# A change to a kernel

A Trainium2 kernel in Tile. Each change is traced through the code before it is run; then its result is given, and at the end why.

## The inputs

From the reference program:

~~~python
kernel_name = 'mk_adaln_d1_jaxref_r8_7fcaa9'
~~~

The reference program's inputs, by name, type and shape:

~~~text
L0_attn_x: float32 [8, 256, 256]
L0_attn_W_qkv: float32 [8192, 256]
L0_attn_W_z: float32 [4096, 256]
L0_attn_W_b: float32 [32, 256]
L0_attn_W_a: float32 [32, 256]
L0_attn_conv_w: float32 [8192, 4]
L0_attn_dt_bias: float32 [32]
L0_attn_A_log: float32 [32]
L0_attn_norm_w: float32 [128]
L0_attn_W_out: float32 [256, 4096]
L0_ffn_w_gate: float32 [256, 1024]
L0_ffn_w_up: float32 [256, 1024]
L0_ffn_w_down: float32 [1024, 256]
L0_c: float32 [8, 256]
L0_wmod: float32 [256, 1536]
~~~

## The kernel

This version passes the check below. Parts that the changes do not touch are left out, as marked.

~~~python
from contextlib import ExitStack
import numpy as np
import concourse.bacc as bacc
import concourse.bass as bass
import concourse.tile as tile
from concourse import mybir
from concourse._compat import with_exitstack
from concourse.bass_utils import run_bass_kernel_spmd
F32 = mybir.dt.float32
AF = mybir.ActivationFunctionType
ALU = mybir.AluOpType
AX = mybir.AxisListType
PSUM = bass.MemoryType.PSUM
DRAM = bass.MemoryType.DRAM
P = 128
LN_EPS = 1e-5
RMS_EPS = 1e-6
L2_EPS2 = 1e-24
MIN_LOG_DECAY = -110.0
KC = 4
Q = 32
NQ = P // Q
GH = 4
PE1 = P + 1
def constant_table():
    i = np.arange(P)
    t, s = i[:, None], i[None, :]
    parts = {
        "identx": t == np.arange(-1, P)[None, :],
        "upto": t <= s,
        "before": t < s,
    }
    where, at = {}, 0
    for name, a in parts.items():
        where[name] = (at, at + a.shape[1])
        at += a.shape[1]
    return np.concatenate([a.astype(np.float32) for a in parts.values()], axis=1), where
@with_exitstack
def adaln_block(
# ... lines 40 to 49 left out
    a_log: bass.AP,
    norm_w: bass.AP,
    w_gate: bass.AP,
    w_up: bass.AP,
    w_down: bass.AP,
    table: bass.AP,
    out: bass.AP,
    where: dict,
):
    nc = tc.nc
    NT, C = x.shape
    CC = C // P
    B = c_t.shape[2]
    T = NT // B
    NCH = T // P
    NTILE = NT // P
    NK = w_heads.shape[0]
    NV = 2 * NK
    NS = 2 * NCH
    NBP = B // 2
    FF = w_gate.shape[1]
    FC = FF // P
    WI = 2 * 640
    assert C == 256 and T == 256 and B % 2 == 0 and NK % GH == 0
    keep = ctx.enter_context(tc.tile_pool(name="keep", bufs=1))
    small = ctx.enter_context(tc.tile_pool(name="small", bufs=4))
    dram = ctx.enter_context(tc.tile_pool(name="dram", bufs=2, space=DRAM))
    ps_in = ctx.enter_context(tc.tile_pool(name="ps_in", bufs=2, space=PSUM))
    ps_inv = ctx.enter_context(tc.tile_pool(name="ps_inv", bufs=3, space=PSUM))
    ps_mix = ctx.enter_context(tc.tile_pool(name="ps_mix", bufs=3, space=PSUM))
    def bank(pool, shape, name):
        return pool.tile(shape, F32, tag=pool.name, name=name)
    consts = keep.tile([P, table.shape[1]], F32, name="consts")
# ... lines 83 to 85 left out
    ident = identx[:, 1:PE1]
    halves = keep.tile([P, 16], F32, name="halves")
    nc.vector.memset(halves, 0.5)
    minus_halves = keep.tile([P, 16], F32, name="minus_halves")
    nc.vector.memset(minus_halves, -0.5)
    def rsqrt(out, in_):
        n = in_.shape[1]
        nc.gpsimd.tensor_tensor(out=out, in0=in_, in1=minus_halves[:, :n], op=ALU.pow)
    x_v = x.rearrange("(n p) c -> p n c", p=P)
    sc_t = keep.tile([P, CC, B], F32, name="sc_t")
    nc.scalar.dma_start(out=sc_t, in_=c_t)
    wmod_v = wmod.rearrange("(k p) (m c) -> p k m c", p=P, m=6)
    conv_sb = keep.tile([P, NK, 4, KC], F32, name="conv_sb")
    nc.scalar.dma_start(out=conv_sb, in_=conv_w)
    norm = keep.tile([P, 1], F32, name="norm")
    nc.scalar.dma_start(out=norm, in_=norm_w)
    nc.scalar.activation(sc_t, sc_t, AF.Silu)
    mod_t = keep.tile([P, 4, CC, B], F32, name="mod_t")
    beta = keep.tile([P, NTILE, NV], F32, name="beta")
    g_in = keep.tile([P, B, NV], F32, name="g_in")
    g_ex = keep.tile([P, B, NV], F32, name="g_ex")
    h_dram = [dram.tile([P, CC, 2 * T], F32, name=f"h_dram{i}", bufs=1) for i in range(NBP)]
    d_dram = dram.tile([NK, B, NCH, 2, PE1], F32, name="d_dram", bufs=1)
    y_dram = [dram.tile([P, 2 * NCH, C], F32, name=f"y_dram{i}", bufs=1) for i in range(NBP)]
    def normed(pool, src, n, tag):
        stats = small.tile([P, n, 6], F32, tag=f"stats{tag}", name=f"stats{tag}")
        mv = small.tile([P, n, 2], F32, tag=f"mv{tag}", name=f"mv{tag}")
        for i in range(n):
            nc.vector.bn_stats(stats[:, i, :], src[:, i, :])
            nc.vector.bn_aggr(mv[:, i, :], stats[:, i, :])
        rstd = small.tile([P, n], F32, tag=f"rstd{tag}", name=f"rstd{tag}")
        nc.vector.tensor_scalar_add(rstd, mv[:, :, 1], LN_EPS)
        rsqrt(rstd, rstd)
        xn = pool.tile([P, n, C], F32, tag=f"xn{tag}", name=f"xn{tag}")
        for i in range(n):
            nc.vector.tensor_scalar(
                xn[:, i, :], src[:, i, :], mv[:, i, 0:1], rstd[:, i : i + 1], ALU.subtract, ALU.mult
            )
        return xn
    def modulated(xn, b, dst, m):
        ps = bank(ps_mix, [P, CC, NCH, P], "ps_h")
        for k in range(CC):
            for i in range(NCH):
                nc.tensor.transpose(ps[:, k, i, :], xn[:, i, k * P : (k + 1) * P], ident)
        for k in range(CC):
            nc.scalar.activation(
                dst[:, k, :],
                ps[:, k].rearrange("p i t -> p (i t)"),
                AF.Identity,
                bias=mod_t[:, m, k, b : b + 1],
                scale=mod_t[:, m + 1, k, b : b + 1],
            )
    with tc.tile_pool(name="start", bufs=2) as start:
        x_sb = start.tile([P, NTILE, C], F32, name="x_sb", bufs=1)
        for b in range(B):
            nc.sync.dma_start(out=x_sb[:, 2 * b : 2 * b + 2, :], in_=x_v[:, 2 * b : 2 * b + 2, :])
        h_t = start.tile([P, CC, NT], F32, name="h_t", bufs=1)
        log_d = start.tile([P, NTILE, NV], F32, name="log_d", bufs=1)
        wmod_ss = start.tile([P, CC, 4, C], F32, name="wmod_ss", bufs=1)
# ... lines 145 to 147 left out
        wba = start.tile([P, CC, 2 * NV], F32, name="wba", bufs=1)
        nc.scalar.dma_start(out=wba, in_=w_ba)
        bias_bc = start.tile([P, NV], F32, name="bias_bc", bufs=1)
        nc.scalar.dma_start(out=bias_bc, in_=dt_bias.partition_broadcast(P))
        rate = start.tile([P, NV], F32, name="rate", bufs=1)
# ... lines 153 to 167 left out
        for b in range(B):
            xn = normed(start, x_sb[:, 2 * b : 2 * b + 2, :], NCH, "a")
            modulated(xn, b, h_t[:, :, b * T : (b + 1) * T], 0)
            if b % 2:
                nc.sync.dma_start(out=h_dram[b // 2], in_=h_t[:, :, (b - 1) * T : (b + 1) * T])
        b_pre = start.tile([P, NTILE, NV], F32, name="b_pre", bufs=1)
        a_pre = start.tile([P, NTILE, NV], F32, name="a_pre", bufs=1)
# ... lines 175 to 196 left out
        y = start.tile([P, NTILE, NV], F32, name="sp_y", bufs=1)
        w = start.tile([P, NTILE, NV], F32, name="sp_w", bufs=1)
        r = start.tile([P, NTILE, NV], F32, name="sp_r", bufs=1)
        nc.scalar.activation(y, a_pre, AF.Abs)
        nc.scalar.activation(y, y, AF.Exp, scale=-1.0)
# ... lines 202 to 217 left out
        ld_odd = start.tile([P, B, NV], F32, name="ld_odd", bufs=1)
        nc.vector.tensor_copy(ld_odd, ld2)
        for mask, dst in (("upto", g_in), ("before", g_ex)):
# ... lines 221 to 230 left out
        dec = start.tile([P, NTILE, NV], F32, name="dec", bufs=1)
        nc.scalar.activation(dec, log_d, AF.Exp)
        nc.vector.memset(dec[0:1], 0.0)
        d_rows = start.tile([NV, NTILE, PE1], F32, name="d_rows", bufs=1)
# ... lines 235 to 244 left out
    with ExitStack() as scope:
        rec_pool = scope.enter_context(tc.tile_pool(name="rec", bufs=6))
        two = scope.enter_context(tc.tile_pool(name="two", bufs=2))
        single = scope.enter_context(tc.tile_pool(name="single", bufs=1))
        mixp = scope.enter_context(tc.tile_pool(name="mixp", bufs=4))
        t_inv = [single.tile([P, 2 * NS, P], F32, name=f"t_inv{i}") for i in range(2)]
        x_even = single.tile([P, 2 * NS, 2 * Q], F32, name="x_even")
        y_odd = single.tile([P, 2 * NS, Q], F32, name="y_odd")
        x_top = single.tile([2 * Q, 2 * NS, 2 * Q], F32, name="x_top")
        w_low = single.tile([P, 2 * NS, P], F32, name="w_low")
        for t in (*t_inv, x_even, y_odd, x_top, w_low):
            nc.gpsimd.memset(t, 0.0)
        def convolved(dst, ps, taps):
            nc.scalar.activation(dst, ps, AF.Copy, scale=taps[:, KC - 1 : KC])
            late = mixp.tile([P, 2, T], F32, tag="late", name="late", bufs=2)
            nc.scalar.activation(
                late[:, :, KC - 1 :], ps[:, :, : T - KC + 1], AF.Copy, scale=taps[:, 0:1]
            )
            for d in range(1, KC - 1):
                nc.vector.scalar_tensor_tensor(
                    out=dst[:, :, d:],
                    in0=ps[:, :, : T - d],
                    scalar=taps[:, KC - 1 - d : KC - d],
                    in1=dst[:, :, d:],
                    op0=ALU.mult,
                    op1=ALU.add,
                )
            nc.gpsimd.tensor_tensor(
                out=dst[:, :, KC - 1 :], in0=dst[:, :, KC - 1 :], in1=late[:, :, KC - 1 :], op=ALU.add
            )
        def projected(w, h_bp, name):
            ps = bank(ps_in, [P, 2, T], name)
            for k in range(CC):
                nc.tensor.matmul(
                    ps.rearrange("p b t -> p (b t)"),
                    lhsT=w[k],
                    rhs=h_bp[:, k, :],
                    start=(k == 0),
                    stop=(k == CC - 1),
                )
            return ps
        def norms2(src, name):
            n2 = small.tile([P, 2, NCH], F32, tag=name, name=name)
# ... lines 288 to 291 left out
            for i in range(2):
                for n in range(NCH):
                    junk = mixp.tile([P, P], F32, tag="junk", name="junk", bufs=2)
# ... lines 295 to 299 left out
        def stage_a(kh, bp, hp, wk, h_bp, scr):
            rec = {"kh": kh, "bp": bp, "hp": hp, "h": h_bp}
            dbc = two.tile([P, 2, NS * PE1], F32, tag="dbc", name="dbc")
            nc.sync.dma_start(
# ... lines 304 to 308 left out
            k_t = rec_pool.tile([P, 2, T], F32, tag="k_t", name="k_t")
# ... lines 310 to 314 left out
            nk = small.tile([P, 2 * NCH], F32, tag="nk", name="nk", bufs=7)
# ... lines 316 to 318 left out
            rk2 = small.tile([P, 2 * NCH], F32, tag="rk2", name="rk2")
            nc.vector.reciprocal(rk2, n2f)
            bk = small.tile([P, 2 * NCH, 2], F32, tag="bk", name="bk")
# ... lines 322 to 327 left out
            diag = single.tile([P, 2 * NS, PE1], F32, tag="diag", name="diag")
# ... lines 329 to 335 left out
            e = rec_pool.tile([P, 2, NS, PE1], F32, tag="e", name="e")
# ... lines 337 to 351 left out
            a_t = rec_pool.tile([P, 2, NS, P], F32, tag="a_t", name="a_t")
# ... lines 353 to 367 left out
        def stage_b(scr, scr_x, scr_y):
            blk = single.tile([P, Q, Q], F32, tag="blk", name="blk")
            nc.sync.dma_start(out=blk, in_=scr)
            xb = single.tile([P, Q, Q], F32, tag="xb", name="xb")
# ... lines 372 to 374 left out
            for j in range(1, Q - 1):
                m = Q - 1 - j
                tmp = single.tile([P, m, j], F32, tag="tmp", name="tmp", bufs=2)
# ... lines 378 to 391 left out
        def prepare(kh, bp, h_bp, wh):
            cv = two.tile([P, 3, 2, T], F32, tag="cv", name="cv")
# ... lines 394 to 398 left out
            gz = two.tile([P, 2, NCH, 2, P], F32, tag="gz", name="gz")
# ... lines 400 to 412 left out
            eps_q = small.tile([P, 2 * NCH], F32, tag="eps_q", name="eps_q")
            nc.vector.tensor_scalar_mul(eps_q, n2.rearrange("p i n -> p (i n)"), RMS_EPS)
            return cv, gz, eps_q
        def levels(rec, scr_x, scr_y, tt):
# ... lines 417 to 419 left out
            for q in range(NQ):
                rows, cols = slice(q * Q, (q + 1) * Q), slice(q * Q, (q + 1) * Q)
                nc.sync.dma_start(out=tt[rows, :, cols], in_=yv[hp, q])
                if q % 2:
                    nc.sync.dma_start(out=y_odd[rows], in_=yv[hp, q])
                else:
                    half = slice(q * Q // 2, q * Q // 2 + Q)
                    nc.sync.dma_start(out=x_even[rows, :, half], in_=xv[hp, q])
                if q < 2:
                    nc.sync.dma_start(out=x_top[rows, :, cols], in_=xv[hp, q])
            a_f = rec["a"].rearrange("p i s t -> p (i s) t")
            NP = 2 * NS
            ps = bank(ps_inv, [P, NP, 2 * Q], "ps_w")
            for s in range(NP):
                nc.tensor.matmul(ps[:, s, :], lhsT=a_f[:, s, :], rhs=x_even[:, s, :], start=True, stop=True)
            nc.vector.tensor_copy(w_low[Q : 2 * Q, :, 0:Q], ps[Q : 2 * Q, :, 0:Q])
            nc.scalar.copy(w_low[3 * Q :, :, 2 * Q : 3 * Q], ps[3 * Q :, :, Q : 2 * Q])
            yield
            ps = bank(ps_inv, [P, NP, Q], "ps_t")
            for s in range(NP):
                nc.tensor.matmul(ps[:, s, :], lhsT=w_low[:, s, :], rhs=y_odd[:, s, :], start=True, stop=True)
            nc.vector.tensor_scalar_mul(tt[0:Q, :, Q : 2 * Q], ps[0:Q], -1.0)
            nc.scalar.activation(tt[2 * Q : 3 * Q, :, 3 * Q :], ps[2 * Q : 3 * Q], AF.Copy, scale=-1.0)
            low = mixp.tile([Q, NP, Q], F32, tag="low", name="low", bufs=1)
# ... lines 444 to 450 left out
            for s in range(NP):
                nc.tensor.matmul(
                    ps[:, s, :], lhsT=a_f[0 : 2 * Q, s, :], rhs=x_top[:, s, :], start=True, stop=True
                )
            w2 = single.tile([P, NP, 2 * Q], F32, tag="w2", name="w2")
            nc.scalar.copy(w2[2 * Q :], ps[2 * Q :])
            yield
            ps = bank(ps_inv, [2 * Q, NP, 2 * Q], "ps_t2")
            for s in range(NP):
                nc.tensor.matmul(
                    ps[:, s, :],
                    lhsT=w2[2 * Q :, s, :],
# ... lines 463 to 468 left out
        def attend(rec, i, cv, gz, eps_q, tt, og_t):
# ... lines 470 to 480 left out
            vn = two.tile([P, NCH, 2, P], F32, tag="vn", name="vn")
# ... lines 482 to 493 left out
            aq = two.tile([P, NCH, 2, P], F32, tag="aq", name="aq")
# ... lines 495 to 500 left out
            cross = two.tile([P, 2, 2, P], F32, tag="cross", name="cross")
# ... lines 502 to 507 left out
            u0 = two.tile([P, 2, P], F32, tag="u", name="u0")
            nc.scalar.copy(u0, ps_u)
            yield
            o = two.tile([P, NCH, 2, P], F32, tag="o", name="o")
# ... lines 512 to 517 left out
            rr = two.tile([P, 2, P], F32, tag="rr", name="rr")
# ... lines 519 to 538 left out
            u1 = two.tile([P, 2, P], F32, tag="u", name="u1")
# ... lines 540 to 545 left out
            ss = small.tile([P, NCH, 2], F32, tag="ss", name="ss")
            for n in range(NCH):
                for h in range(2):
                    junk = mixp.tile([P, P], F32, tag="junk", name="junk", bufs=2)
# ... lines 550 to 560 left out
            rs = small.tile([P, NS], F32, tag="rs", name="rs")
            rsqrt(rs, ss.rearrange("p n h -> p (n h)"))
            gate = gz[:, i]
            nc.gpsimd.tensor_tensor(
                out=gate,
                in0=gate,
                in1=rs.rearrange("p (n h) -> p n h", h=2)[:, :, :, None].to_broadcast([P, NCH, 2, P]),
                op=ALU.mult,
            )
            og = mixp.tile([P, NCH, 2, P], F32, tag="og", name="og", bufs=2)
            nc.vector.tensor_tensor(out=og, in0=o, in1=gate, op=ALU.mult)
# ... lines 572 to 576 left out
            nc.scalar.activation(og_t, ps_g, AF.Copy, scale=norm)
        def shares(ya, first, og_p, wo):
            for i in range(2):
                ps_y = bank(ps_mix, [P, NCH, C], "ps_y")
# ... lines 581 to 596 left out
        def tokens(bp):
            if bp not in h_now:
                h_now[bp] = two.tile([P, CC, 2 * T], F32, tag="h_bp", name=f"h_bp{bp}")
                nc.sync.dma_start(out=h_now[bp], in_=h_dram[bp])
            return h_now[bp]
        groups = [(bp, k0) for bp in range(NBP) for k0 in range(0, NK, GH)]
        def ahead(g, recs, scratch):
            bp, k0 = groups[g]
            scr = dram.tile([P, Q, Q], F32, tag="scr", name="scr")
            scr_x = dram.tile([P, Q, Q], F32, tag="scr_x", name="scr_x")
            scr_y = dram.tile([P, Q, Q], F32, tag="scr_y", name="scr_y")
            scratch[:] = scr_x, scr_y
            h_bp = tokens(bp)
            wk = two.tile([P, GH, CC, P], F32, tag="wk", name="wk")
            nc.scalar.dma_start(out=wk, in_=w_keys[k0 // GH])
            for hp in range(GH):
                for rec in stage_a(k0 + hp, bp, hp, wk, h_bp, scr):
                    if not recs or recs[-1] is not rec:
                        recs.append(rec)
                    yield 3.0
            for _ in stage_b(scr, scr_x, scr_y):
                yield 1.0
        def all_of(gen):
            for _ in gen:
                pass
# ... lines 622 to 624 left out
        ya = og_p = wo = None
        waiting = iter(())
        for g, (bp, k0) in enumerate(groups):
            if k0 == 0:
                ya = two.tile([P, 2 * NCH, C], F32, tag="ya", name="ya")
# ... lines 630 to 632 left out
            for hp in range(GH):
                rec = recs[hp]
                wh = two.tile([P, WI], F32, tag="wh", name="wh")
# ... lines 636 to 639 left out
                if hp % 2 == 0:
                    turns.append(waiting)
                    og_p = two.tile([P, 2, 2, NCH, 2, P], F32, tag="og_p", name="og_p", bufs=1)
                    wo = two.tile([P, 2, 2, C], F32, tag="wo", name="wo", bufs=1)
# ... lines 644 to 648 left out
                    )
                    waiting = shares(ya, k0 + hp == 0, og_p, wo)
                second = [attend(rec, i, *shared, tt, og_p[:, hp % 2, i]) for i in range(2)]
                while turns or second:
# ... lines 653 to 661 left out
            all_of(background)
            if k0 + GH == NK:
                all_of(waiting)
                nc.sync.dma_start(out=y_dram[bp], in_=ya)
            recs, scratch = next_recs, next_scratch
    wpool = ctx.enter_context(tc.tile_pool(name="weights", bufs=1))
    wmod_gates = wpool.tile([P, CC, 2, C], F32, name="wmod_gates")
    for k in range(CC):
        nc.scalar.dma_start(out=wmod_gates[:, k], in_=wmod_v[:, k, 2:6:3, :])
    wg = wpool.tile([P, CC, FF], F32, name="wg")
    nc.sync.dma_start(out=wg, in_=w_gate.rearrange("(k p) f -> p k f", p=P))
    wu = wpool.tile([P, CC, FF], F32, name="wu")
    nc.scalar.dma_start(out=wu, in_=w_up.rearrange("(k p) f -> p k f", p=P))
    wd = wpool.tile([P, FC, C], F32, name="wd")
    nc.sync.dma_start(out=wd, in_=w_down.rearrange("(k p) c -> p k c", p=P))
    fp = ctx.enter_context(tc.tile_pool(name="ffn", bufs=2))
    out_v = out.rearrange("(n p) c -> p n c", p=P)
    for b in range(B):
        sc_b = fp.tile([P, CC, P], F32, tag="sc_b", name="sc_b")
        nc.vector.tensor_copy(sc_b, sc_t[:, :, b : b + 1].to_broadcast([P, CC, P]))
        ps = bank(ps_mix, [P, 2, C], "ps_gate")
        for k in range(CC):
            nc.tensor.matmul(
                ps.rearrange("p m c -> p (m c)"),
                lhsT=sc_b[:, k, :],
                rhs=wmod_gates[:, k].rearrange("p m c -> p (m c)"),
                start=(k == 0),
                stop=(k == CC - 1),
            )
        gab = fp.tile([P, 2, C], F32, tag="gab", name="gab")
        sgn = fp.tile([P, 2, C], F32, tag="sgn", name="sgn")
        nc.scalar.activation(gab, ps, AF.Abs)
        nc.vector.tensor_scalar_max(gab, gab, 0.25)
        nc.vector.tensor_scalar(sgn, ps, 0.0, 2.0, ALU.is_ge, ALU.mult)
        nc.vector.scalar_tensor_tensor(
            out=gab, in0=sgn, scalar=-1.0, in1=gab, op0=ALU.add, op1=ALU.mult
        )
        y_b = fp.tile([P, NCH, C], F32, tag="y_b", name="y_b")
        nc.sync.dma_start(out=y_b, in_=y_dram[b // 2][:, b % 2 * NCH : (b % 2 + 1) * NCH, :])
        x_b = fp.tile([P, NCH, C], F32, tag="x_b", name="x_b")
        nc.scalar.dma_start(out=x_b, in_=x_v[:, 2 * b : 2 * b + 2, :])
        x1 = fp.tile([P, NCH, C], F32, tag="x1", name="x1")
        nc.vector.tensor_tensor(
            out=x1, in0=y_b, in1=gab[:, 0:1, :].to_broadcast([P, NCH, C]), op=ALU.mult
        )
        nc.vector.tensor_tensor(out=x1, in0=x1, in1=x_b, op=ALU.add)
        xn = normed(fp, x1, NCH, "b")
        h2 = fp.tile([P, CC, T], F32, tag="h2", name="h2")
        modulated(xn, b, h2, 2)
        for n in range(NCH):
            hid = fp.tile([P, FF], F32, tag="hid", name="hid")
            for f0 in range(0, FF, 512):
                pair = []
                for wt, pool in ((wg, ps_in), (wu, ps_inv)):
                    ps = bank(pool, [P, 512], "ps_ff")
                    for k in range(CC):
                        nc.tensor.matmul(
                            ps,
                            lhsT=h2[:, k, n * P : (n + 1) * P],
                            rhs=wt[:, k, f0 : f0 + 512],
                            start=(k == 0),
                            stop=(k == CC - 1),
                        )
                    pair.append(ps)
                nc.scalar.activation(hid[:, f0 : f0 + 512], pair[0], AF.Silu)
                nc.vector.tensor_tensor(
                    out=hid[:, f0 : f0 + 512], in0=hid[:, f0 : f0 + 512], in1=pair[1], op=ALU.mult
                )
            mag = fp.tile([P, FF // 4, 4], F32, tag="mag", name="mag")
            nc.scalar.activation(mag.rearrange("p g i -> p (g i)"), hid, AF.Abs)
            c1 = fp.tile([P, FF // 4, 3], F32, tag="c1", name="c1")
            c2 = fp.tile([P, FF // 4, 2], F32, tag="c2", name="c2")
            c3 = fp.tile([P, FF // 4, 1], F32, tag="c3", name="c3")
            for lag, cmp in ((1, c1), (2, c2), (3, c3)):
                nc.vector.tensor_tensor(
                    out=cmp, in0=mag[:, :, : 4 - lag], in1=mag[:, :, lag:], op=ALU.is_ge
                )
            d = fp.tile([P, FF // 4, 4], F32, tag="d", name="d")
            nc.vector.tensor_tensor(out=d[:, :, 0:1], in0=c1[:, :, 0:1], in1=c3, op=ALU.add)
            nc.vector.tensor_tensor(
                out=d[:, :, 1:3], in0=c1[:, :, 1:3], in1=c1[:, :, 0:2], op=ALU.subtract
            )
            nc.vector.scalar_tensor_tensor(
                out=d[:, :, 3:4], in0=c1[:, :, 2:3], scalar=-1.0, in1=c3, op0=ALU.mult, op1=ALU.subtract
            )
            nc.vector.tensor_tensor(out=d[:, :, 0:2], in0=d[:, :, 0:2], in1=c2, op=ALU.add)
            nc.vector.tensor_tensor(out=d[:, :, 2:4], in0=d[:, :, 2:4], in1=c2, op=ALU.subtract)
            hid_v = hid.rearrange("p (g i) -> p g i", i=4)
            hs = fp.tile([P, FF], F32, tag="hs", name="hs")
            hs_v = hs.rearrange("p (g i) -> p g i", i=4)
            for e in range(4):
                nc.vector.scalar_tensor_tensor(
                    out=hs_v[:, :, e],
                    in0=d[:, :, e],
                    scalar=1.5 - e,
                    in1=hid_v[:, :, e],
                    op0=ALU.is_ge,
                    op1=ALU.mult,
                )
            hs_t = fp.tile([P, FC, P], F32, tag="hs_t", name="hs_t")
            for f0 in range(0, FC, 4):
                ps = bank(ps_mix, [P, 4, P], "ps_ht")
                for f in range(4):
                    nc.tensor.transpose(ps[:, f, :], hs[:, (f0 + f) * P : (f0 + f + 1) * P], ident)
                nc.scalar.copy(hs_t[:, f0 : f0 + 4, :], ps)
            ps = bank(ps_mix, [P, C], "ps_out")
            for f in range(FC):
                nc.tensor.matmul(
                    ps, lhsT=hs_t[:, f, :], rhs=wd[:, f, :], start=(f == 0), stop=(f == FC - 1)
                )
            res = fp.tile([P, C], F32, tag="res", name="res")
            nc.vector.tensor_tensor(out=res, in0=gab[:, 1, :], in1=ps, op=ALU.mult)
            nc.vector.tensor_tensor(out=res, in0=res, in1=x1[:, n, :], op=ALU.add)
            nc.sync.dma_start(out=out_v[:, 2 * b + n, :], in_=res)
def by_partition(a):
    return a.reshape(-1, P, a.shape[1]).transpose(1, 0, 2)
def kernel(**inputs):
    get = {k: np.asarray(v) for k, v in inputs.items()}
    x = get["L0_attn_x"]
    B, T, C = x.shape
    conv_w = get["L0_attn_conv_w"]
    w_qkv, w_z = get["L0_attn_W_qkv"], get["L0_attn_W_z"]
    NV = get["L0_attn_W_b"].shape[0]
    NK = NV // 2
    def per_head(a):
        r = a.reshape(4 * NK, P, -1)
        return np.stack([r[NK : 2 * NK], r[:NK], r[2 * NK :: 2], r[2 * NK + 1 :: 2]], axis=1)
    by_head = per_head(w_qkv)
    w_k = by_head[:, 0].transpose(2, 0, 1).reshape(C // P, P, NK // GH, GH, P).transpose(2, 1, 3, 0, 4)
    rows = np.concatenate([by_head[:, 1:].reshape(NK, 3 * P, C), w_z.reshape(NK, 2 * P, C)], axis=1)
    w_in = rows.transpose(0, 2, 1).reshape(NK, C // P, P, 5 * P).transpose(0, 2, 1, 3)
    w_o = get["L0_attn_W_out"].T.reshape(NK, 2, P, C).transpose(0, 2, 1, 3)
    w_heads = np.concatenate([w_in.reshape(NK, P, -1), w_o.reshape(NK, P, -1)], axis=2)
    table, where = constant_table()
    arrays = {
        "x": x.reshape(B * T, C),
        "c_t": by_partition(get["L0_c"].T),
        "wmod": get["L0_wmod"],
        "w_keys": w_k,
        "w_heads": w_heads,
        "w_ba": by_partition(np.concatenate([get["L0_attn_W_b"], get["L0_attn_W_a"]], axis=0).T),
        "conv_w": per_head(conv_w).transpose(2, 0, 1, 3),
        "dt_bias": get["L0_attn_dt_bias"],
        "a_log": get["L0_attn_A_log"],
        "norm_w": get["L0_attn_norm_w"].reshape(P, 1),
        "w_gate": get["L0_ffn_w_gate"],
        "w_up": get["L0_ffn_w_up"],
        "w_down": get["L0_ffn_w_down"],
        "table": table,
    }
    nc = bacc.Bacc("TRN2", target_bir_lowering=False, num_devices=1)
    sent, args = {}, {}
    for name, a in arrays.items():
        a = np.ascontiguousarray(a)
        sent[f"in_{name}"] = a
        args[name] = nc.dram_tensor(f"in_{name}", a.shape, mybir.dt.from_np(a.dtype), kind="ExternalInput").ap()
    args["out"] = nc.dram_tensor("out_0", (B * T, C), F32, kind="ExternalOutput").ap()
    with tile.TileContext(nc, schedule_with_timeline_sim=True) as tc:
        adaln_block(tc, **args, where=where)
    r = run_bass_kernel_spmd(nc, [sent], core_ids=[0])
    return r.results[0]["out_0"].reshape(B, T, C)
~~~

## The check

Each version is built for the chip and then run in the instruction-level simulator with its race detector on. The run must end, and the outputs must be finite and agree with the reference within bounds. A version can fail by a data race, a semaphore race, a deadlock, NaN or inf, wrong values, a read of memory that it has not written, or a refusal by the build. The simulator fills memory that was never written with NaN and refuses most reads of bytes that still belong to an earlier tile. Tile gives a tile its slot at its first write; tiles of one tag take their slots in the order in which the code first writes them, while other ready work may be reordered; a deadlock over slots is found when the kernel is built.

## Change 1, to the kernel above

~~~diff
--- before.py
+++ after.py
@@ -49,8 +49,7 @@
     dt_bias: bass.AP,
     a_log: bass.AP,
     norm_w: bass.AP,
-    w_gate: bass.AP,
-    w_up: bass.AP,
+    w_ff: bass.AP,
     w_down: bass.AP,
     table: bass.AP,
     out: bass.AP,
@@ -67,8 +66,7 @@
     NV = 2 * NK
     NS = 2 * NCH
     NBP = B // 2
-    FF = w_gate.shape[1]
-    FC = FF // P
+    NG = w_ff.shape[0]
     WI = 2 * 640
     assert C == 256 and T == 256 and B % 2 == 0 and NK % GH == 0
     keep = ctx.enter_context(tc.tile_pool(name="keep", bufs=1))
@@ -104,9 +102,10 @@
     beta = keep.tile([P, NTILE, NV], F32, name="beta")
     g_in = keep.tile([P, B, NV], F32, name="g_in")
     g_ex = keep.tile([P, B, NV], F32, name="g_ex")
+    y_of = [keep.tile([P, 2 * NCH, C], F32, name=f"y{i}") for i in range(2)]
     h_dram = [dram.tile([P, CC, 2 * T], F32, name=f"h_dram{i}", bufs=1) for i in range(NBP)]
     d_dram = dram.tile([NK, B, NCH, 2, PE1], F32, name="d_dram", bufs=1)
-    y_dram = [dram.tile([P, 2 * NCH, C], F32, name=f"y_dram{i}", bufs=1) for i in range(NBP)]
+    gate_dram = dram.tile([B, 2, C], F32, name="gate_dram", bufs=1)
     def normed(pool, src, n, tag):
         stats = small.tile([P, n, 6], F32, tag=f"stats{tag}", name=f"stats{tag}")
         mv = small.tile([P, n, 2], F32, tag=f"mv{tag}", name=f"mv{tag}")
@@ -123,9 +122,10 @@
             )
         return xn
     def modulated(xn, b, dst, m):
-        ps = bank(ps_mix, [P, CC, NCH, P], "ps_h")
+        n = xn.shape[1]
+        ps = bank(ps_mix, [P, CC, n, P], "ps_h")
         for k in range(CC):
-            for i in range(NCH):
+            for i in range(n):
                 nc.tensor.transpose(ps[:, k, i, :], xn[:, i, k * P : (k + 1) * P], ident)
         for k in range(CC):
             nc.scalar.activation(
@@ -135,6 +135,96 @@
                 bias=mod_t[:, m, k, b : b + 1],
                 scale=mod_t[:, m + 1, k, b : b + 1],
             )
+    out_v = out.rearrange("(n p) c -> p n c", p=P)
+    def feed_forward(pool, b, n, y_all):
+        x1 = pool.tile([P, 1, C], F32, tag="x1", name="x1")
+        nc.sync.dma_start(out=x1, in_=x_v[:, NCH * b + n : NCH * b + n + 1, :])
+        gate = pool.tile([P, C], F32, tag="gate", name="gate")
+        nc.sync.dma_start(out=gate, in_=gate_dram[b, 0].partition_broadcast(P))
+        yield
+        yg = pool.tile([P, C], F32, tag="tokens", name="yg")
+        nc.vector.tensor_tensor(out=yg, in0=y_all[:, b % 2 * NCH + n, :], in1=gate, op=ALU.mult)
+        nc.vector.tensor_tensor(out=x1[:, 0, :], in0=x1[:, 0, :], in1=yg, op=ALU.add)
+        gate = pool.tile([P, C], F32, tag="gate", name="gate")
+        nc.sync.dma_start(out=gate, in_=gate_dram[b, 1].partition_broadcast(P))
+        xn = normed(pool, x1, 1, "b")
+        yield
+        h2 = pool.tile([P, CC, P], F32, tag="h2", name="h2")
+        modulated(xn, b, h2, 2)
+        yield
+        hid = pool.tile([P, NG, 4, P], F32, tag="hid", name="hid")
+        for j in range(NG):
+            pair = [bank(ps_inv, [P, 4, P], f"ps_ff{a}") for a in range(2)]
+            for i in range(0, 4, 2):
+                for a in range(2):
+                    w = pool.tile([P, CC, 2, P], F32, tag="w_ff", name="w_ff", bufs=3)
+                    nc.sync.dma_start(out=w, in_=w_ff[j, i // 2, a])
+                    for l in range(2):
+                        for k in range(CC):
+                            nc.tensor.matmul(
+                                pair[a][:, i + l, :],
+                                lhsT=w[:, k, l, :],
+                                rhs=h2[:, k, :],
+                                start=(k == 0),
+                                stop=(k == CC - 1),
+                            )
+                yield
+            hj = hid[:, j]
+            nc.scalar.activation(hj, pair[0], AF.Silu)
+            nc.vector.tensor_tensor(out=hj, in0=hj, in1=pair[1], op=ALU.mult)
+            mag = pool.tile([P, 4, P], F32, tag="mag", name="mag")
+            nc.scalar.activation(mag, hj, AF.Abs)
+            yield
+            c1 = pool.tile([P, 3, P], F32, tag="c1", name="c1")
+            c2 = pool.tile([P, 2, P], F32, tag="c2", name="c2")
+            c3 = pool.tile([P, 1, P], F32, tag="c3", name="c3")
+            for lag, cmp in ((1, c1), (2, c2), (3, c3)):
+                nc.vector.tensor_tensor(
+                    out=cmp, in0=mag[:, : 4 - lag], in1=mag[:, lag:], op=ALU.is_ge
+                )
+            yield
+            d = mag
+            nc.vector.tensor_tensor(out=d[:, 0:1], in0=c1[:, 0:1], in1=c3, op=ALU.add)
+            nc.vector.scalar_tensor_tensor(
+                out=d[:, 1:3], in0=c1[:, 1:3], scalar=1.0, in1=c1[:, 0:2], op0=ALU.add, op1=ALU.subtract
+            )
+            nc.vector.scalar_tensor_tensor(
+                out=d[:, 3:4], in0=c1[:, 2:3], scalar=-1.0, in1=c3, op0=ALU.mult, op1=ALU.subtract
+            )
+            nc.vector.tensor_tensor(out=d[:, 0:2], in0=d[:, 0:2], in1=c2, op=ALU.add)
+            nc.vector.scalar_tensor_tensor(
+                out=d[:, 2:4], in0=d[:, 2:4], scalar=1.0, in1=c2, op0=ALU.add, op1=ALU.subtract
+            )
+            yield
+            for i, m, least in ((0, 3, 1.5), (3, 1, -0.5)):
+                nc.vector.scalar_tensor_tensor(
+                    out=hj[:, i : i + m],
+                    in0=d[:, i : i + m],
+                    scalar=least,
+                    in1=hj[:, i : i + m],
+                    op0=ALU.is_ge,
+                    op1=ALU.mult,
+                )
+            yield
+        ps = bank(ps_inv, [P, C], "ps_out")
+        for j in range(NG):
+            for i in range(0, 4, 2):
+                w = pool.tile([P, 2, C], F32, tag="w_ff", name="w_dn", bufs=3)
+                nc.sync.dma_start(out=w, in_=w_down[j, i // 2])
+                for l in range(2):
+                    nc.tensor.matmul(
+                        ps,
+                        lhsT=hid[:, j, i + l, :],
+                        rhs=w[:, l, :],
+                        start=(j + i + l == 0),
+                        stop=(j == NG - 1 and i + l == 3),
+                    )
+        res = pool.tile([P, C], F32, tag="tokens", name="res")
+        nc.vector.tensor_tensor(out=res, in0=gate, in1=ps, op=ALU.mult)
+        nc.vector.tensor_tensor(out=res, in0=res, in1=x1[:, 0, :], op=ALU.add)
+        nc.sync.dma_start(out=out_v[:, NCH * b + n, :], in_=res)
+        yield
+    FEED_STEPS = 3 + 6 * NG + 1
     with tc.tile_pool(name="start", bufs=2) as start:
         x_sb = start.tile([P, NTILE, C], F32, name="x_sb", bufs=1)
         for b in range(B):
@@ -165,6 +255,27 @@
         nc.vector.tensor_copy(mod_t, ps_m)
         for m in (1, 3):
             nc.vector.tensor_scalar_add(mod_t[:, m], mod_t[:, m], 1.0)
+        wmod_gates = start.tile([P, CC, 2, C], F32, name="wmod_gates", bufs=1)
+        for k in range(CC):
+            nc.scalar.dma_start(out=wmod_gates[:, k], in_=wmod_v[:, k, 2:6:3, :])
+        ps = bank(ps_mix, [B, 2, C], "ps_gate")
+        for k in range(CC):
+            nc.tensor.matmul(
+                ps.rearrange("b m c -> b (m c)"),
+                lhsT=sc_t[:, k, :],
+                rhs=wmod_gates[:, k].rearrange("p m c -> p (m c)"),
+                start=(k == 0),
+                stop=(k == CC - 1),
+            )
+        gates = start.tile([B, 2, C], F32, name="gates", bufs=1)
+        sgn = start.tile([B, 2, C], F32, name="sgn", bufs=1)
+        nc.scalar.activation(gates, ps, AF.Abs)
+        nc.vector.tensor_scalar_max(gates, gates, 0.25)
+        nc.vector.tensor_scalar(sgn, ps, 0.0, 2.0, ALU.is_ge, ALU.mult)
+        nc.vector.scalar_tensor_tensor(
+            out=gates, in0=sgn, scalar=-1.0, in1=gates, op0=ALU.add, op1=ALU.mult
+        )
+        nc.sync.dma_start(out=gate_dram, in_=gates)
         for b in range(B):
             xn = normed(start, x_sb[:, 2 * b : 2 * b + 2, :], NCH, "a")
             modulated(xn, b, h_t[:, :, b * T : (b + 1) * T], 0)
@@ -244,23 +355,20 @@
             )
     with ExitStack() as scope:
         rec_pool = scope.enter_context(tc.tile_pool(name="rec", bufs=6))
+        feed_pool = scope.enter_context(tc.tile_pool(name="feed", bufs=1))
         two = scope.enter_context(tc.tile_pool(name="two", bufs=2))
         single = scope.enter_context(tc.tile_pool(name="single", bufs=1))
         mixp = scope.enter_context(tc.tile_pool(name="mixp", bufs=4))
         t_inv = [single.tile([P, 2 * NS, P], F32, name=f"t_inv{i}") for i in range(2)]
-        x_even = single.tile([P, 2 * NS, 2 * Q], F32, name="x_even")
-        y_odd = single.tile([P, 2 * NS, Q], F32, name="y_odd")
-        x_top = single.tile([2 * Q, 2 * NS, 2 * Q], F32, name="x_top")
-        w_low = single.tile([P, 2 * NS, P], F32, name="w_low")
-        for t in (*t_inv, x_even, y_odd, x_top, w_low):
+        a_sub = single.tile([2 * Q, 2 * NS, 2 * Q], F32, name="a_sub")
+        top_low = single.tile([P, 2 * NS, 2 * Q], F32, name="top_low")
+        x_top, w2 = top_low[0 : 2 * Q], top_low[2 * Q :]
+        w_odd = single.tile([2 * Q, 2 * NS, 2 * Q], F32, name="w_odd")
+        for t in (*t_inv, a_sub, top_low, w_odd):
             nc.gpsimd.memset(t, 0.0)
         def convolved(dst, ps, taps):
             nc.scalar.activation(dst, ps, AF.Copy, scale=taps[:, KC - 1 : KC])
-            late = mixp.tile([P, 2, T], F32, tag="late", name="late", bufs=2)
-            nc.scalar.activation(
-                late[:, :, KC - 1 :], ps[:, :, : T - KC + 1], AF.Copy, scale=taps[:, 0:1]
-            )
-            for d in range(1, KC - 1):
+            for d in range(1, KC):
                 nc.vector.scalar_tensor_tensor(
                     out=dst[:, :, d:],
                     in0=ps[:, :, : T - d],
@@ -269,9 +377,6 @@
                     op0=ALU.mult,
                     op1=ALU.add,
                 )
-            nc.gpsimd.tensor_tensor(
-                out=dst[:, :, KC - 1 :], in0=dst[:, :, KC - 1 :], in1=late[:, :, KC - 1 :], op=ALU.add
-            )
         def projected(w, h_bp, name):
             ps = bank(ps_in, [P, 2, T], name)
             for k in range(CC):
@@ -299,7 +404,7 @@
             return n2
         def stage_a(kh, bp, hp, wk, h_bp, scr):
             rec = {"kh": kh, "bp": bp, "hp": hp, "h": h_bp}
-            dbc = two.tile([P, 2, NS * PE1], F32, tag="dbc", name="dbc")
+            dbc = single.tile([P, 2, NS * PE1], F32, tag="dbc", name="dbc")
             nc.sync.dma_start(
                 out=dbc,
                 in_=d_dram[kh, 2 * bp : 2 * bp + 2]
@@ -349,7 +454,7 @@
                     kc = k_t[:, i, n * P : (n + 1) * P]
                     nc.tensor.matmul(ps[:, i * NCH + n, :], lhsT=kc, rhs=kc, start=True, stop=True)
             yield rec
-            a_t = rec_pool.tile([P, 2, NS, P], F32, tag="a_t", name="a_t")
+            a_t = rec_pool.tile([P, 2, NS, P], F32, tag="a_t", name="a_t", bufs=5)
             rec["a"] = a_t
             for i in range(2):
                 nc.vector.tensor_tensor(
@@ -417,29 +522,34 @@
             hp = rec["hp"]
             xv = scr_x.rearrange("(g s q) a b -> g q a s b", g=GH, q=NQ)
             yv = scr_y.rearrange("(g s q) a b -> g q a s b", g=GH, q=NQ)
+            a_f = rec["a"].rearrange("p i s t -> p (i s) t")
+            NP = 2 * NS
+            x_even = single.tile([2 * Q, 2 * NS, Q], F32, tag="x_even", name="x_even")
+            y_odd = single.tile([2 * Q, 2 * NS, Q], F32, tag="y_odd", name="y_odd")
             for q in range(NQ):
                 rows, cols = slice(q * Q, (q + 1) * Q), slice(q * Q, (q + 1) * Q)
                 nc.sync.dma_start(out=tt[rows, :, cols], in_=yv[hp, q])
+                half = slice(q // 2 * Q, (q // 2 + 1) * Q)
                 if q % 2:
-                    nc.sync.dma_start(out=y_odd[rows], in_=yv[hp, q])
+                    nc.sync.dma_start(out=y_odd[half], in_=yv[hp, q])
                 else:
-                    half = slice(q * Q // 2, q * Q // 2 + Q)
-                    nc.sync.dma_start(out=x_even[rows, :, half], in_=xv[hp, q])
+                    nc.sync.dma_start(
+                        out=a_sub[half, :, half], in_=a_f[rows, :, (q + 1) * Q : (q + 2) * Q]
+                    )
+                    nc.sync.dma_start(out=x_even[half], in_=xv[hp, q])
                 if q < 2:
                     nc.sync.dma_start(out=x_top[rows, :, cols], in_=xv[hp, q])
-            a_f = rec["a"].rearrange("p i s t -> p (i s) t")
-            NP = 2 * NS
-            ps = bank(ps_inv, [P, NP, 2 * Q], "ps_w")
+            ps = bank(ps_inv, [2 * Q, NP, Q], "ps_w")
             for s in range(NP):
-                nc.tensor.matmul(ps[:, s, :], lhsT=a_f[:, s, :], rhs=x_even[:, s, :], start=True, stop=True)
-            nc.vector.tensor_copy(w_low[Q : 2 * Q, :, 0:Q], ps[Q : 2 * Q, :, 0:Q])
-            nc.scalar.copy(w_low[3 * Q :, :, 2 * Q : 3 * Q], ps[3 * Q :, :, Q : 2 * Q])
-            yield
-            ps = bank(ps_inv, [P, NP, Q], "ps_t")
+                nc.tensor.matmul(ps[:, s, :], lhsT=a_sub[:, s, :], rhs=x_even[:, s, :], start=True, stop=True)
+            nc.vector.tensor_copy(w_odd[0:Q, :, 0:Q], ps[0:Q])
+            nc.scalar.copy(w_odd[Q:, :, Q:], ps[Q:])
+            yield
+            ps = bank(ps_inv, [2 * Q, NP, Q], "ps_t")
             for s in range(NP):
-                nc.tensor.matmul(ps[:, s, :], lhsT=w_low[:, s, :], rhs=y_odd[:, s, :], start=True, stop=True)
+                nc.tensor.matmul(ps[:, s, :], lhsT=w_odd[:, s, :], rhs=y_odd[:, s, :], start=True, stop=True)
             nc.vector.tensor_scalar_mul(tt[0:Q, :, Q : 2 * Q], ps[0:Q], -1.0)
-            nc.scalar.activation(tt[2 * Q : 3 * Q, :, 3 * Q :], ps[2 * Q : 3 * Q], AF.Copy, scale=-1.0)
+            nc.scalar.activation(tt[2 * Q : 3 * Q, :, 3 * Q :], ps[Q:], AF.Copy, scale=-1.0)
             low = mixp.tile([Q, NP, Q], F32, tag="low", name="low", bufs=1)
             nc.vector.transpose(
                 low.rearrange("p s t -> p (s t)"),
@@ -450,16 +560,19 @@
             ps = bank(ps_inv, [P, NP, 2 * Q], "ps_w2")
             for s in range(NP):
                 nc.tensor.matmul(
-                    ps[:, s, :], lhsT=a_f[0 : 2 * Q, s, :], rhs=x_top[:, s, :], start=True, stop=True
-                )
-            w2 = single.tile([P, NP, 2 * Q], F32, tag="w2", name="w2")
-            nc.scalar.copy(w2[2 * Q :], ps[2 * Q :])
+                    ps[2 * Q :, s, :],
+                    lhsT=a_f[0 : 2 * Q, s, 2 * Q :],
+                    rhs=x_top[:, s, :],
+                    start=True,
+                    stop=True,
+                )
+            nc.scalar.copy(w2, ps[2 * Q :])
             yield
             ps = bank(ps_inv, [2 * Q, NP, 2 * Q], "ps_t2")
             for s in range(NP):
                 nc.tensor.matmul(
                     ps[:, s, :],
-                    lhsT=w2[2 * Q :, s, :],
+                    lhsT=w2[:, s, :],
                     rhs=tt[2 * Q :, s, 2 * Q :],
                     start=True,
                     stop=True,
@@ -560,15 +673,17 @@
             )
             rs = small.tile([P, NS], F32, tag="rs", name="rs")
             rsqrt(rs, ss.rearrange("p n h -> p (n h)"))
-            gate = gz[:, i]
-            nc.gpsimd.tensor_tensor(
-                out=gate,
-                in0=gate,
-                in1=rs.rearrange("p (n h) -> p n h", h=2)[:, :, :, None].to_broadcast([P, NCH, 2, P]),
-                op=ALU.mult,
-            )
             og = mixp.tile([P, NCH, 2, P], F32, tag="og", name="og", bufs=2)
-            nc.vector.tensor_tensor(out=og, in0=o, in1=gate, op=ALU.mult)
+            for n in range(NCH):
+                for h in range(2):
+                    nc.vector.scalar_tensor_tensor(
+                        out=og[:, n, h, :],
+                        in0=o[:, n, h, :],
+                        scalar=rs[:, 2 * n + h : 2 * n + h + 1],
+                        in1=gz[:, i, n, h, :],
+                        op0=ALU.mult,
+                        op1=ALU.mult,
+                    )
             yield
             ps_g = bank(ps_mix, [P, NCH, 2, P], "ps_gt")
             for n in range(NCH):
@@ -607,8 +722,8 @@
             scr_y = dram.tile([P, Q, Q], F32, tag="scr_y", name="scr_y")
             scratch[:] = scr_x, scr_y
             h_bp = tokens(bp)
-            wk = two.tile([P, GH, CC, P], F32, tag="wk", name="wk")
-            nc.scalar.dma_start(out=wk, in_=w_keys[k0 // GH])
+            wk = single.tile([P, GH, CC, P], F32, tag="wk", name="wk")
+            nc.sync.dma_start(out=wk, in_=w_keys[k0 // GH])
             for hp in range(GH):
                 for rec in stage_a(k0 + hp, bp, hp, wk, h_bp, scr):
                     if not recs or recs[-1] is not rec:
@@ -622,14 +737,16 @@
         work = 3.0 * 4 * GH + Q
         recs, scratch = [], []
         all_of(ahead(0, recs, scratch))
-        ya = og_p = wo = None
+        og_p = wo = None
         waiting = iter(())
+        units = []
         for g, (bp, k0) in enumerate(groups):
-            if k0 == 0:
-                ya = two.tile([P, 2 * NCH, C], F32, tag="ya", name="ya")
+            ya = y_of[bp % 2]
             next_recs, next_scratch = [], []
             background = ahead(g + 1, next_recs, next_scratch) if g + 1 < len(groups) else iter(())
             done, rounds, total = 0.0, 0, 12 * GH
+            feed = units.pop(0) if units else iter(())
+            fed = 0
             for hp in range(GH):
                 rec = recs[hp]
                 wh = two.tile([P, WI], F32, tag="wh", name="wh")
@@ -659,122 +776,26 @@
                         if step is None:
                             break
                         done += step
+                    while fed < FEED_STEPS * rounds / total:
+                        fed += 1
+                        next(feed, None)
             all_of(background)
+            all_of(feed)
             if k0 + GH == NK:
                 all_of(waiting)
-                nc.sync.dma_start(out=y_dram[bp], in_=ya)
+                waiting = iter(())
+                if bp + 1 < NBP:
+                    units = [feed_forward(feed_pool, 2 * bp + j // NCH, j % NCH, ya) for j in range(2 * NCH)]
             recs, scratch = next_recs, next_scratch
-    wpool = ctx.enter_context(tc.tile_pool(name="weights", bufs=1))
-    wmod_gates = wpool.tile([P, CC, 2, C], F32, name="wmod_gates")
-    for k in range(CC):
-        nc.scalar.dma_start(out=wmod_gates[:, k], in_=wmod_v[:, k, 2:6:3, :])
-    wg = wpool.tile([P, CC, FF], F32, name="wg")
-    nc.sync.dma_start(out=wg, in_=w_gate.rearrange("(k p) f -> p k f", p=P))
-    wu = wpool.tile([P, CC, FF], F32, name="wu")
-    nc.scalar.dma_start(out=wu, in_=w_up.rearrange("(k p) f -> p k f", p=P))
-    wd = wpool.tile([P, FC, C], F32, name="wd")
-    nc.sync.dma_start(out=wd, in_=w_down.rearrange("(k p) c -> p k c", p=P))
-    fp = ctx.enter_context(tc.tile_pool(name="ffn", bufs=2))
-    out_v = out.rearrange("(n p) c -> p n c", p=P)
-    for b in range(B):
-        sc_b = fp.tile([P, CC, P], F32, tag="sc_b", name="sc_b")
-        nc.vector.tensor_copy(sc_b, sc_t[:, :, b : b + 1].to_broadcast([P, CC, P]))
-        ps = bank(ps_mix, [P, 2, C], "ps_gate")
-        for k in range(CC):
-            nc.tensor.matmul(
-                ps.rearrange("p m c -> p (m c)"),
-                lhsT=sc_b[:, k, :],
-                rhs=wmod_gates[:, k].rearrange("p m c -> p (m c)"),
-                start=(k == 0),
-                stop=(k == CC - 1),
-            )
-        gab = fp.tile([P, 2, C], F32, tag="gab", name="gab")
-        sgn = fp.tile([P, 2, C], F32, tag="sgn", name="sgn")
-        nc.scalar.activation(gab, ps, AF.Abs)
-        nc.vector.tensor_scalar_max(gab, gab, 0.25)
-        nc.vector.tensor_scalar(sgn, ps, 0.0, 2.0, ALU.is_ge, ALU.mult)
-        nc.vector.scalar_tensor_tensor(
-            out=gab, in0=sgn, scalar=-1.0, in1=gab, op0=ALU.add, op1=ALU.mult
-        )
-        y_b = fp.tile([P, NCH, C], F32, tag="y_b", name="y_b")
-        nc.sync.dma_start(out=y_b, in_=y_dram[b // 2][:, b % 2 * NCH : (b % 2 + 1) * NCH, :])
-        x_b = fp.tile([P, NCH, C], F32, tag="x_b", name="x_b")
-        nc.scalar.dma_start(out=x_b, in_=x_v[:, 2 * b : 2 * b + 2, :])
-        x1 = fp.tile([P, NCH, C], F32, tag="x1", name="x1")
-        nc.vector.tensor_tensor(
-            out=x1, in0=y_b, in1=gab[:, 0:1, :].to_broadcast([P, NCH, C]), op=ALU.mult
-        )
-        nc.vector.tensor_tensor(out=x1, in0=x1, in1=x_b, op=ALU.add)
-        xn = normed(fp, x1, NCH, "b")
-        h2 = fp.tile([P, CC, T], F32, tag="h2", name="h2")
-        modulated(xn, b, h2, 2)
-        for n in range(NCH):
-            hid = fp.tile([P, FF], F32, tag="hid", name="hid")
-            for f0 in range(0, FF, 512):
-                pair = []
-                for wt, pool in ((wg, ps_in), (wu, ps_inv)):
-                    ps = bank(pool, [P, 512], "ps_ff")
-                    for k in range(CC):
-                        nc.tensor.matmul(
-                            ps,
-                            lhsT=h2[:, k, n * P : (n + 1) * P],
-                            rhs=wt[:, k, f0 : f0 + 512],
-                            start=(k == 0),
-                            stop=(k == CC - 1),
-                        )
-                    pair.append(ps)
-                nc.scalar.activation(hid[:, f0 : f0 + 512], pair[0], AF.Silu)
-                nc.vector.tensor_tensor(
-                    out=hid[:, f0 : f0 + 512], in0=hid[:, f0 : f0 + 512], in1=pair[1], op=ALU.mult
-                )
-            mag = fp.tile([P, FF // 4, 4], F32, tag="mag", name="mag")
-            nc.scalar.activation(mag.rearrange("p g i -> p (g i)"), hid, AF.Abs)
-            c1 = fp.tile([P, FF // 4, 3], F32, tag="c1", name="c1")
-            c2 = fp.tile([P, FF // 4, 2], F32, tag="c2", name="c2")
-            c3 = fp.tile([P, FF // 4, 1], F32, tag="c3", name="c3")
-            for lag, cmp in ((1, c1), (2, c2), (3, c3)):
-                nc.vector.tensor_tensor(
-                    out=cmp, in0=mag[:, :, : 4 - lag], in1=mag[:, :, lag:], op=ALU.is_ge
-                )
-            d = fp.tile([P, FF // 4, 4], F32, tag="d", name="d")
-            nc.vector.tensor_tensor(out=d[:, :, 0:1], in0=c1[:, :, 0:1], in1=c3, op=ALU.add)
-            nc.vector.tensor_tensor(
-                out=d[:, :, 1:3], in0=c1[:, :, 1:3], in1=c1[:, :, 0:2], op=ALU.subtract
-            )
-            nc.vector.scalar_tensor_tensor(
-                out=d[:, :, 3:4], in0=c1[:, :, 2:3], scalar=-1.0, in1=c3, op0=ALU.mult, op1=ALU.subtract
-            )
-            nc.vector.tensor_tensor(out=d[:, :, 0:2], in0=d[:, :, 0:2], in1=c2, op=ALU.add)
-            nc.vector.tensor_tensor(out=d[:, :, 2:4], in0=d[:, :, 2:4], in1=c2, op=ALU.subtract)
-            hid_v = hid.rearrange("p (g i) -> p g i", i=4)
-            hs = fp.tile([P, FF], F32, tag="hs", name="hs")
-            hs_v = hs.rearrange("p (g i) -> p g i", i=4)
-            for e in range(4):
-                nc.vector.scalar_tensor_tensor(
-                    out=hs_v[:, :, e],
-                    in0=d[:, :, e],
-                    scalar=1.5 - e,
-                    in1=hid_v[:, :, e],
-                    op0=ALU.is_ge,
-                    op1=ALU.mult,
-                )
-            hs_t = fp.tile([P, FC, P], F32, tag="hs_t", name="hs_t")
-            for f0 in range(0, FC, 4):
-                ps = bank(ps_mix, [P, 4, P], "ps_ht")
-                for f in range(4):
-                    nc.tensor.transpose(ps[:, f, :], hs[:, (f0 + f) * P : (f0 + f + 1) * P], ident)
-                nc.scalar.copy(hs_t[:, f0 : f0 + 4, :], ps)
-            ps = bank(ps_mix, [P, C], "ps_out")
-            for f in range(FC):
-                nc.tensor.matmul(
-                    ps, lhsT=hs_t[:, f, :], rhs=wd[:, f, :], start=(f == 0), stop=(f == FC - 1)
-                )
-            res = fp.tile([P, C], F32, tag="res", name="res")
-            nc.vector.tensor_tensor(out=res, in0=gab[:, 1, :], in1=ps, op=ALU.mult)
-            nc.vector.tensor_tensor(out=res, in0=res, in1=x1[:, n, :], op=ALU.add)
-            nc.sync.dma_start(out=out_v[:, 2 * b + n, :], in_=res)
+    tail = ctx.enter_context(tc.tile_pool(name="tail", bufs=2))
+    units = [feed_forward(tail, B - 2 + j // NCH, j % NCH, y_of[(NBP - 1) % 2]) for j in range(2 * NCH)]
+    while units:
+        units = [u for u in units if next(u, units) is not units]
 def by_partition(a):
     return a.reshape(-1, P, a.shape[1]).transpose(1, 0, 2)
+def by_four(w):
+    C, F = w.shape
+    return w.reshape(C // P, P, F // (4 * P), P, 2, 2).transpose(2, 4, 1, 0, 5, 3)
 def kernel(**inputs):
     get = {k: np.asarray(v) for k, v in inputs.items()}
     x = get["L0_attn_x"]
@@ -792,6 +813,8 @@
     w_in = rows.transpose(0, 2, 1).reshape(NK, C // P, P, 5 * P).transpose(0, 2, 1, 3)
     w_o = get["L0_attn_W_out"].T.reshape(NK, 2, P, C).transpose(0, 2, 1, 3)
     w_heads = np.concatenate([w_in.reshape(NK, P, -1), w_o.reshape(NK, P, -1)], axis=2)
+    w_down = get["L0_ffn_w_down"]
+    w_down = w_down.reshape(w_down.shape[0] // (4 * P), P, 2, 2, C).transpose(0, 2, 1, 3, 4)
     table, where = constant_table()
     arrays = {
         "x": x.reshape(B * T, C),
@@ -804,9 +827,8 @@
         "dt_bias": get["L0_attn_dt_bias"],
         "a_log": get["L0_attn_A_log"],
         "norm_w": get["L0_attn_norm_w"].reshape(P, 1),
-        "w_gate": get["L0_ffn_w_gate"],
-        "w_up": get["L0_ffn_w_up"],
-        "w_down": get["L0_ffn_w_down"],
+        "w_ff": np.stack([by_four(get["L0_ffn_w_gate"]), by_four(get["L0_ffn_w_up"])], axis=2),
+        "w_down": w_down,
         "table": table,
     }
     nc = bacc.Bacc("TRN2", target_bir_lowering=False, num_devices=1)
~~~

### Trace

1. The diff, in order.
   - Arguments: `w_ff` replaces `w_gate`/`w_up`; `NG = w_ff.shape[0]`.
   - `keep` gains two `y_of` tiles; `gate_dram` replaces `y_dram`.
   - `modulated` takes its block count from `xn`.
   - New generator `feed_forward`: tags `x1`, `gate`, `tokens`, `h2`, `hid`, `w_ff`, `mag`, `c1`..`c3`, and PSUM pool `ps_inv`.
   - `start` computes both gates for all batches and stores them to `gate_dram`.
   - Recurrence scope: new pool `feed` (bufs=1); `a_sub`, `top_low`, `w_odd` replace the larger inverse operands.
   - `convolved` loses `late`; `dbc` and `wk` move to `single`; `a_t` gets 5 slots.
   - `levels` is compacted; `attend` folds `rs` into `og`.
   - The group loop steps one `feed` unit; a `tail` pool (bufs=2) runs the last units together.
   - Host: `by_four`, reshaped `w_down`.

2. Host layout. `by_four` splits the feature index as f = 512j + 4p + 2u + l and transposes to [j, u, channel p, k, l, p]. The stack on axis 2 gives `w_ff[j, i // 2, a]` = [P, CC, 2, P], the shape of `w`. `w_down[j, i // 2]` = [p, l, C] holds row 512j + 4p + 2u + l. `hid[:, j, i + l, :]` has feature p on partitions and tokens on columns, so it serves directly as `lhsT`. The layouts agree.

3. Mask thresholds. The old test was `d >= 1.5 - e`: 1.5, 0.5, -0.5, -1.5. The new code adds 1 to entries 1 and 2, then 1 to entries 2 and 3, so offsets are 0, 1, 2, 1. Thresholds become 1.5, 1.5, 1.5, -0.5, which is `((0, 3, 1.5), (3, 1, -0.5))`. `d = mag` is overwritten only after the three comparisons read it. This is sound.

4. PSUM use of one pair. `pair[a][:, i + l, :]` puts four k-groups in one 2 KiB bank. Each group finishes k=0,1 before the next `start=True`. The Trainium skill's PSUM page says a first matmul clears bits, not data, so finished columns survive.

5. `levels`. For q=0 and q=2, `a_sub[half, :, half]` takes rows 0:32, columns 32:64 and rows 64:96, columns 96:128. Off-diagonal blocks remain zero from the memset. The product `ps[0:Q]` is the old `ps[Q:2Q, :, 0:Q]`, and `ps[Q:]` the old `ps[3Q:, :, Q:2Q]`. `w_odd` times `y_odd` then yields old rows 0:32 and 64:96, copied to the same places of `tt`. Both halves of `x_even` and `y_odd` are written. `ps[2 * Q :, s, :]` starts at partition 64 with 64 columns from `lhsT`, a legal column tile. `w2` and `tt[2 * Q :]` both start at partition 64. Nothing wrong in the printed lines.

6. Other recurrence edits. `range(1, KC)` covers tap 0 at d=3 via `taps[:, KC-1-d : KC-d]` = `taps[:, 0:1]`, so `late` is replaced exactly. `og` = o·rs·gz uses column 2n+h, as the broadcast did. The a_t reduction means the next group's a_t for head hp reuses the slot of the current head hp-1. The readers printed are `a_f` in `levels`. The pacing line and possible other readers are left out, so no verdict rests here.

7. Gates. `lhsT=sc_t[:, k, :]` is [P, B], output [B, 2, C], 2 KiB per partition. `gate_dram` is written before any `feed_forward` is advanced, and it is a tracked DRAM tile. `y_of[bp % 2]` for group pair bp is read during bp+1, which writes the other buffer. Sound.

8. `feed` with bufs=1. One unit runs at a time, and `all_of(feed)` ends it before the next. `gate` is allocated twice, but the first is last read by the `yg` product before the second DMA. `tokens` holds `yg`, whose last read is the add into `x1`, and then `res`. Yields: 3 + 6·NG + 1 equals `FEED_STEPS`. `ps_inv` keeps one of three slots free of the pair. No cycle appears in these lines alone.

9. `tail`. The assertion `T == 256` gives NCH = 2, so `units` holds 2·NCH = 4 generators. `units = [u for u in units if next(u, units) is not units]` advances all four once per pass. The pool gives each tag 2 slots. Code order of first writes, for units u0..u3:
   - `x1`: u0, u1, u2, u3 (pass 1).
   - `gate`: u0, u1, u2, u3 (pass 1), then second gates u0..u3 (pass 2).
   - `tokens`: `yg` of u0, u1, u2, u3 (pass 2), then `res` of u0..u3 (last pass).

   Can u2 obtain `x1`? It needs the slot of u0 or u1. That tile is last read by `nc.vector.tensor_tensor(out=res, in0=res, in1=x1[:, 0, :], op=ALU.add)`, at that unit's end.

10. Follow `tokens`. The `yg` of u0 and u1 are released after their adds, since both have `x1`. Then `yg` of u2 and u3 take the two slots; their products need only `y_all` and `gate`. Their release needs `out=x1[:, 0, :], in0=x1[:, 0, :], in1=yg`, which needs the `x1` of u2 and u3. Those wait for u0 and u1 to finish. Finishing u0 writes `res`, the fifth `tokens` tile, which cannot overtake and has no slot. Cycle: u0 `res` → u2 or u3 `yg` release → u2 or u3 `x1` → u0 or u1 `x1` release → their `res`. Could reordering break it? First writes within one tag stay in code order, and every edge is a slot or data dependency, so other ready work cannot help.

11. A second cycle, were the first absent. In pass 4 the units ask for 8 `ps_inv` tiles with 3 slots: u0's pair and u1's first hold them. u0's i=2 weights are the ninth `w_ff` tile, behind u1's second and both of u2's weights. Those three fill `bufs=3` and wait for PSUM banks. u0's pair is released only after its i=2 matmuls. That also closes on itself.

12. Weighing. The host layout, mask, gates and compacted inverse hold in the printed lines. A space total cannot be formed with declarations left out; several buffers shrink and `tail` opens after the recurrence scope. The tail's four interleaved generators over two slots wait on each other on every schedule, which the build's slot check should meet before any value exists. The forecast is a deadlock over slots.

Verdict before the run: it deadlocks (chance of passing: 4 in 100).

### Result

The version deadlocked.

~~~text
DeadlockException: Deadlock detected!
Tile x1_23497 (needed by I-23498, InstDMACopy from kernel.py::141) is waiting for a slot of tag 'x1' (without tag= or offset=, a tile's tag is its name) of pool 'tail' (bufs=2); all of that tag's slots are held by x1_23489, x1_23493.
Tile gate_23536 (needed by I-23537, InstDMACopy from kernel.py::149) is waiting for a slot of tag 'gate' (without tag= or offset=, a tile's tag is its name) of pool 'tail' (bufs=2); all of that tag's slots are held by gate_23508, gate_23522.
Tile w_ff_23633 (needed by I-23634, InstDMACopy from kernel.py::161) is waiting for a slot of tag 'w_ff' (without tag= or offset=, a tile's tag is its name) of pool 'tail' (bufs=3); all of that tag's slots are held by w_ff_23609, w_ff_23618, w_ff_23624.
Tile ps_ff1_23602 (needed by I-23611, InstMatmult from kernel.py::164) is waiting for a slot of tag 'ps_inv' of pool 'ps_inv' (bufs=3); all of that tag's slots are held by ps_ff0_23586, ps_ff0_23601, ps_ff1_23587.
If the tiles on a line above must be live at the same time, raise bufs= for their tag or give some of them another tag.
  line 841, in kernel: with tile.TileContext(nc, schedule_with_timeline_sim=True) as tc:
~~~

## Trying a fix

Steps 9 to 11 found this: x1_23489 and x1_23493 of u0 and u1 block u2's x1_23497; bufs=3 of w_ff and ps_inv close step 11's cycle. The gate line is u2's second gate behind theirs. Two units per pass need only two slots per tag.

~~~diff
--- before.py
+++ after.py
@@ -789,7 +789,8 @@
             recs, scratch = next_recs, next_scratch
     tail = ctx.enter_context(tc.tile_pool(name="tail", bufs=2))
-    units = [feed_forward(tail, B - 2 + j // NCH, j % NCH, y_of[(NBP - 1) % 2]) for j in range(2 * NCH)]
-    while units:
-        units = [u for u in units if next(u, units) is not units]
+    for n in range(0, 2 * NCH, 2):
+        units = [feed_forward(tail, B - 2 + j // NCH, j % NCH, y_of[(NBP - 1) % 2]) for j in range(n, n + 2)]
+        while units:
+            units = [u for u in units if next(u, units) is not units]
 def by_partition(a):
     return a.reshape(-1, P, a.shape[1]).transpose(1, 0, 2)
~~~

Two units fit bufs=2. Four PSUM requests still meet three slots, but only u1's ps_ff1 waits: its single w_ff leaves two slots for u0's i=2 weights, so u0's pair completes and frees a bank. The same holds at j=1. No tile is added. The chief risk is an error in values or in left-out lines that the build failure hid, such as fewer than four groups per bp leaving feed units unrun. Chance of passing: 87 in 100.

The patched version passed the check.

The passing run confirms that advancing two units at a time clears the build's deadlock, and that the failure hid no second fault that this check finds; the patched version was not run on a chip. The patch cures the fault, and gives up interleaving all four tail units. More `tail` and `w_ff` slots are another place to mend. "Two units per pass need only two slots per tag" is false for `ps_inv` and `w_ff` together: with two slots in each, the first unit's pair would hold both banks and the second unit's first two weights both `w_ff` slots, so the first unit's i=2 weights would have none. The forecast's "fewer than four groups per bp" was a guess; the printed lines give NK = 16 and GH = 4, so four groups per bp.

## Why change 1 failed

The rule is the one stated under "The check": a tile gets its slot at first write, in code order within a tag. A unit that needs a later tile of a full tag therefore waits for units whose tiles came first in code order. That wait becomes a deadlock where those units in turn need a tile that stands behind tiles which the waiting units hold or have asked for, and those tiles leave it no slot of its tag. In `feed`, the same lines ran one unit at a time, and before the change the closing loop finished each `n` before the next.

On a chip. The build stops while the instructions are being ordered, so no program exists and nothing reaches a chip.

The trace in hindsight. The forecast of a deadlock over slots was right. Steps 9 and 11 decided it, and step 11's account matches the message's weights and banks. By the order of the numbers, the waiting `w_ff_23633` is u3's first weight, the seventh `w_ff` tile of the tail; u0's i=2 weights stand behind it.

Step 9 is false in "The pool gives each tag 2 slots": `w_ff` carries `bufs=3`, as step 11 then uses.

Step 10's `tokens` cycle follows from the code, but the message lists no `tokens` wait; the stop came at the weights and banks, so ranking it ahead of step 11 is not borne out. The patched version has neither cycle: with two units, no `yg` waits for the `x1` of a third, and the second unit's one waiting weight leaves two `w_ff` slots for the first.

The patched version leaves `levels`, the gates and the mask untouched and passes, which settles those doubts in the simulator.

To carry over. When several generators sharing a pool are advanced in turn, count each tag's first writes per pass against its slots, and check for tiles held across a `yield` whose release needs a later tile of a full tag.
